# A change to a kernel

A Trainium2 kernel in Tile. Each change is traced through the code before it is run; then its result is given, and at the end why.

## The inputs

The reference program's inputs, by name, type and shape:

~~~text
x: float32 [16, 64, 64, 128]
L0_conv_wf0: float32 [128, 128]
L0_conv_uf0: float32 [128, 128]
L0_conv_bf0: float32 [128]
L0_conv_wf1: float32 [128, 128]
L0_conv_uf1: float32 [128, 128]
L0_conv_bf1: float32 [128]
L0_conv_wi: float32 [128, 128]
L0_conv_ui: float32 [128, 128]
L0_conv_bi: float32 [128]
L0_conv_wo: float32 [128, 128]
L0_conv_uo: float32 [128, 128]
L0_conv_bo: float32 [128]
L0_conv_wc: float32 [128, 128]
L0_conv_uc: float32 [128, 128]
L0_conv_bc: float32 [128]
L1_attn_gamma: float32 [128]
L1_attn_beta: float32 [128]
L1_attn_w_qkv: float32 [128, 384]
L1_attn_w_out: float32 [128, 128]
L1_attn_b_out: float32 [128]
L1_attn_conv_w: float32 [8, 1, 33, 1]
L1_ffn_W: float32 [128, 128]
L1_ffn_V: float32 [128, 128]
L1_ffn_gamma: float32 [128]
L1_ffn_beta: float32 [128]
~~~

## The kernel

This version passes the check below. Parts that the changes do not touch are left out, as marked.

~~~python
from contextlib import ExitStack
import concourse.bass as bass
import concourse.tile as tile
from concourse import bass_isa, mybir
from concourse.masks import make_identity
from concourse._compat import with_exitstack
F32 = mybir.dt.float32
AF = mybir.ActivationFunctionType
ALU = mybir.AluOpType
AX = mybir.AxisListType
PSUM = bass.MemoryType.PSUM
DRAM = bass.MemoryType.DRAM
P = 128
STEPS = 32
HALF = STEPS // 2
AHEAD = 7
PLACE = (0, 2, 1, 3, 2, 0, 3, 1)
EPS = 1e-5
def inv_std(nc, pool, out, var, mhalf, tag):
    p, n = var.shape
    ve = pool.tile([P, n], F32, tag=f"{tag}_ve", name=f"{tag}_ve")
    nc.gpsimd.tensor_scalar(ve[:p], var, EPS, None, ALU.add)
    nc.gpsimd.tensor_tensor(out, ve[:p], mhalf[:p, :n], ALU.pow)
def group_stats(nc, tc, x, ident, mhalf, gmean, grstd, aside):
    B, D0, D1, F = x.shape
    N = D0 * D1
    K = N // P
    GS = 4
    LAST = 2
    with ExitStack() as ctx:
        cp = ctx.enter_context(tc.tile_pool(name="gs_c", bufs=1))
        ld = ctx.enter_context(tc.tile_pool(name="gs_ld", bufs=12))
        sp = ctx.enter_context(tc.tile_pool(name="gs_s", bufs=2))
        ps = ctx.enter_context(tc.tile_pool(name="gs_ps", bufs=4, space=PSUM))
        ps1 = ctx.enter_context(tc.tile_pool(name="gs_ps1", bufs=1, space=PSUM))
        avg = cp.tile([P, P], F32, name="gs_avg")
# ... lines 37 to 44 left out
        def images(b0, b1):
            v = Images()
            v.b0, v.n, v.cols = b0, b1 - b0, slice(b0, b1)
            for name, w in (("mv", 2), ("dev", 1), ("ve", 1)):
                setattr(v, name, cp.tile([P, v.n, w], F32, name=f"gs_{name}{b0}"))
            return v
        def centre(v, copy, eng):
            mg = ps1.tile([P, B], F32, tag="mg", name="gs_mg")[:, : v.n]
            dev = v.dev[:, :, 0]
            nc.tensor.matmul(mg, avg, v.mv[:, :, 0], start=True, stop=True)
            copy(gmean[:, v.cols], mg)
            eng.tensor_tensor(dev, v.mv[:, :, 0], gmean[:, v.cols], ALU.subtract)
            eng.tensor_tensor(dev, dev, dev, ALU.mult)
            eng.tensor_tensor(dev, dev, v.mv[:, :, 1], ALU.add)
        def spread(v, copy):
            vg = ps1.tile([P, B], F32, tag="vg", name="gs_vg")[:, : v.n]
            ve = v.ve[:, :, 0]
            nc.tensor.matmul(vg, avg, v.dev[:, :, 0], start=True, stop=True)
            copy(ve, vg)
            nc.gpsimd.tensor_scalar(ve, ve, EPS, None, ALU.add)
            nc.gpsimd.tensor_tensor(grstd[:, v.cols], ve, mhalf[:, : v.n], ALU.pow)
        first, last = images(0, B - LAST), images(B - LAST, B)
        for b in range(B):
            v = first if b < last.b0 else last
            rows = x[b].rearrange("i j f -> (i j) f").rearrange("(p k) f -> p k f", k=K)
            st = sp.tile([P, K // 4, 6], F32, tag="st", name="gs_st")
            for q in range(K // 4):
                if q % 2 == 0:
                    xb = ld.tile([P, 8, F], F32, tag="xb", name="gs_xb")
                    nc.sync.dma_start(out=xb, in_=rows[:, 4 * q : 4 * q + 8, :])
                tp = ps.tile([P, 4, P], F32, tag="tp", name="gs_tp")
# ... lines 76 to 86 left out
def lstm_tiles(nc, cp, shape, w, u, bias):
    B, D0, F = shape
    S = 2
    HB = B // S
    KT = D0 * HB // P
    wt, ut, bt = [], [], []
    for g in range(5):
        a = cp.tile([P, P], F32, name=f"ls_w{g}")
        nc.scalar.dma_start(out=a, in_=w[g])
        wt.append(a)
        a = cp.tile([P, P], F32, name=f"ls_u{g}")
        nc.scalar.dma_start(out=a, in_=u[g])
        ut.append(a)
        a = cp.tile([P, 1], F32, name=f"ls_b{g}")
        nc.scalar.dma_start(out=a, in_=bias[g].rearrange("(p o) -> p o", o=1))
        bt.append(a)
    hs = [cp.tile([P, S, D0 + 1, HB], F32, name=f"ls_h{k}") for k in range(2)]
    cs = [cp.tile([P, S, D0 + 1, HB], F32, name=f"ls_cell{k}") for k in range(2)]
    for a in (*hs, *cs):
        nc.vector.memset(a, 0.0)
    xs = [cp.tile([P, KT, F], F32, name=f"ls_xt{k}") for k in range(AHEAD + 4)]
    for a in xs:
        nc.gpsimd.memset(a, 0.0)
    rows = [cp.tile([P, KT, 2 * F + 4], F32, name=f"ls_tt{k}") for k in range(7)]
    for a in rows:
        nc.vector.memset(a[:, :, F : F + 4], 1.0)
    moments = [cp.tile([P, KT, 2], F32, name=f"ls_mv{k}") for k in range(len(rows))]
    for a in moments:
        nc.vector.memset(a, 1.0)
    later = cp.tile([P, P // HB], F32, name="ls_later")
# ... lines 117 to 121 left out
def lstm_grid(nc, tc, x, fixed, stats, ident, mhalf, gmean, grstd, t1, acc):
    B, D0, D1, F = x.shape
    S = 2
    HB = B // S
    T = P // HB
    NC = D0 * HB
    KT = NC // P
    xv = x.rearrange("b i j f -> (i j) b f")
    tv = t1.rearrange("b n f -> n b f")
    with ExitStack() as ctx:
# ... lines 132 to 148 left out
            def part(a, first):
                return a[:, s0:s1, first : first + v.n].rearrange("p s c b -> p s (c b)")
# ... lines 151 to 159 left out
        def view(v, a):
            return a[:, v.off : v.off + v.cols].rearrange("p (s x) -> p s x", s=v.ns)
        def span(v, s, i, c):
            n = (v.hi - v.base) * HB
            return slice((s - v.s0) * n + (i - v.base) * HB, (s - v.s0) * n + (i - v.base + c) * HB)
        def inner(v, i, c):
            first = max(i, v.lo)
            r = v.d + (D1 - 1) * first
            return slice((first - i) * HB, c * HB), slice(r, r + (D1 - 1) * (i + c - first - 1) + 1, D1 - 1)
        def norm(v, a):
            return a[:, v.s0 * HB : v.s1 * HB].rearrange("p (s b) -> p s b", b=HB)[:, :, None, :].to_broadcast([P, v.ns, v.n, HB])
        def load(v, eng=nc.sync):
            for k, s, i, c in v.tiles:
                rows, cells = inner(v, i, c)
                eng.dma_start(out=v.xt[rows, k, :], in_=xv[cells, s * HB : s * HB + HB])
        def enter(vs):
            xp = ps_t.tile([P, NC], F32, tag="xp", name="ls_xp")
# ... lines 177 to 183 left out
            for v in vs:
                if v is v.first:
                    v.xn = wk.tile([P, NC], F32, tag="xn", name="ls_xn", bufs=4)
# ... lines 187 to 191 left out
        def add_states(v):
            v.hsum = wk.tile([P, NC], F32, tag="hsum", name="ls_hsum")[:, : v.cols].rearrange("p (s x) -> p s x", s=v.ns)
            nc.vector.tensor_add(v.hsum, v.hu, v.hl)
        def gate_x(v, g):
            v.z[g] = ps_z.tile([P, NC], F32, tag="z", name="ls_z")
            nc.tensor.matmul(v.z[g][:, : v.total], wt[g], v.xn[:, : v.total], start=True, stop=True)
        def gate_h(v, g):
            hin = (v.hu, v.hl)[g] if g < 2 else v.hsum
            z = v.first.z[g][:, v.off : v.off + v.cols]
            nc.tensor.matmul(view(v, v.first.z[g]), ut[g], hin, start=False, stop=True, skip_group_check=True)
            a = wk.tile([P, NC], F32, tag=f"g{g}", name=f"ls_g{g}", bufs=3)
            nc.scalar.activation(a[:, : v.cols], z, AF.Tanh if g == 4 else AF.Sigmoid, bias=bt[g])
            v.a[g] = a[:, : v.cols].rearrange("p (s x) -> p s x", s=v.ns)
        def turn(v):
            hq = ps_t.tile([P, KT, P], F32, tag="hq", name="ls_hq")
            for k, s, i, c in v.tiles:
                q = c * HB
                j = (i - v.base) * HB
                nc.tensor.transpose(hq[:q, k, :], v.rows_of[:, s - v.s0, j : j + q], ident)
            for q, k0, k1 in v.parts:
                nc.vector.tensor_add(v.tt[:q, k0:k1, 0:F], hq[:q, k0:k1, :], v.xt[:q, k0:k1, :])
        def measure(v):
            for k, s, i, c in v.tiles:
                q = c * HB
                st = sm.tile([P, 6], F32, tag="st", name="ls_st")
                nc.vector.bn_stats(st[:q], v.tt[:q, k, 0:F])
                nc.vector.bn_aggr(v.mv[:q, k, :], st[:q])
        def factors(v):
            k = len(v.tiles)
            mean, var = v.mv[:, 0:k, 0], v.mv[:, 0:k, 1]
            ve = sm.tile([P, 2, KT], F32, tag="ve", name="ls_ve")
# ... lines 223 to 233 left out
            v.nb = sm.tile([P, KT], F32, tag="nb", name="ls_nb")
            nc.gpsimd.tensor_scalar(v.tt[:, 0:k, F], mean, -1.0, None, ALU.mult)
            nc.gpsimd.tensor_tensor(v.nb[:, :k], v.tt[:, 0:k, F], v.tt[:, 0:k, F + 3], ALU.mult)
        def normalise(v):
            for k, s, i, c in v.tiles:
                q = c * HB
                nc.scalar.activation(
                    v.tt[:q, k, F + 4 :], v.tt[:q, k, 0:F], AF.Identity, bias=v.nb[:q, k : k + 1],
                    scale=v.tt[:q, k, F + 3 : F + 4],
                )
        def store(v):
            for k, s, i, c in v.tiles:
                rows, cells = inner(v, i, c)
                nc.sync.dma_start(out=tv[cells, s * HB : s * HB + HB], in_=v.tt[rows, k, :])
        def collect(v):
            for q, k0, k1 in v.parts:
                i = v.tiles[k0][2] // T
                a = acc[:q, v.s0 : v.s1, i : i + (k1 - k0) // v.ns, :]
                y = v.tt[:q, k0:k1, F + 4 :].rearrange("p (s t) f -> p s t f", s=v.ns)
                nc.vector.tensor_tensor(a, a, y, ALU.add)
# ... lines 254 to 280 left out
        def get(t):
            return units[t] if 0 <= t < len(units) else None
# ... lines 283 to 322 left out
        ):
            stats([lambda a=a: [load(v, nc.scalar) for v in units[a : min(a + 2, AHEAD)]] for a in range(0, AHEAD, 2)])
            wk = ctx.enter_context(tc.tile_pool(name="ls_wk", bufs=2, reuse_waits="tile"))
            sm = ctx.enter_context(tc.tile_pool(name="ls_sm", bufs=4, reuse_waits="tile"))
            ps_z = ctx.enter_context(tc.tile_pool(name="ls_psz", bufs=6, space=PSUM, reuse_waits="tile"))
            ps_t = ctx.enter_context(tc.tile_pool(name="ls_pst", bufs=1, space=PSUM, reuse_waits="tile"))
# ... lines 329 to 338 left out
def column(nc, pool, vec, name):
    a = pool.tile([P, 1], F32, name=name)
    nc.scalar.dma_start(out=a, in_=vec.rearrange("(p o) -> p o", o=1))
    return a
def head_mask(nc, pool, heads):
    mask = pool.tile([P, heads], F32, name="head_mask")
    nc.gpsimd.memset(mask, 1.0)
    dh = P // heads
    for base, sign in ((0, 1), (dh - 1, -1)):
        nc.gpsimd.affine_select(
            out=mask, in_=mask, compare_op=ALU.is_ge, fill=0.0, base=base,
            pattern=[[-dh * sign, heads]], channel_multiplier=sign,
        )
    return mask
def landmarks(nc, tc, acc, gamma, beta, wqkv, mask, ident, qm, km, pinvT):
    B, M = qm.shape[1], qm.shape[3]
    H = mask.shape[1]
    NP = H // 2
    ITERS = 6
    GI = 8
    NT = NP * B // GI
    FLIP = range(NT * 3 // 8)
    W = GI // 2
    E = P // NP
    halves = [slice(0, M), slice(M, P)]
    with ExitStack() as ctx:
        cp = ctx.enter_context(tc.tile_pool(name="lm_c", bufs=1))
        wk = ctx.enter_context(tc.tile_pool(name="lm_wk", bufs=4))
        ps = ctx.enter_context(tc.tile_pool(name="lm_ps", bufs=8, space=PSUM))
        def bank():
            return ps.tile([P, GI, M], F32, tag="bank", name="lm_bank")
        def wide(n):
            return [ps.tile([P, W, n], F32, tag="bank", name="lm_bank") for _ in range(2)]
        def tiles(name, n=NT):
            return [cp.tile([P, GI, M], F32, name=f"lm_{name}{k}") for k in range(n)]
        gm = cp.tile([P, 1], F32, name="lm_gm")
        nc.vector.tensor_scalar(gm, gamma, 1.0 / M, None, ALU.mult)
        side = cp.tile([P, 2], F32, name="lm_side")
        nc.vector.tensor_reduce(side, mask.rearrange("p (n j) -> p j n", j=2), AX.X, ALU.add)
        qside = cp.tile([P, 2], F32, name="lm_qside")
        nc.vector.tensor_scalar(qside, side, 0.25, None, ALU.mult)
        eye = cp.tile([P, M + 2], F32, name="lm_eye")
# ... lines 381 to 383 left out
        for v in (7.0, 15.0, 13.0):
            t = cp.tile([P, GI, M], F32, name=f"lm_eye{int(v)}")
            nc.vector.tensor_scalar(t, eye[:, None, 0:M].to_broadcast([P, GI, M]), v, None, ALU.mult)
            eyes.append(t)
        kl = cp.tile([P, B, M], F32, name="lm_kl")
        PZ = [cp.tile([P, GI, 2, M], F32, name=f"lm_pz{k}") for k in range(NT)]
        PP, X = ([a[:, :, i] for a in PZ] for i in range(2))
        XT, BD, A = (tiles(n) for n in ("xt", "b", "a"))
        PT = tiles("pt", len(FLIP))
        total = cp.tile([P, NT, GI], F32, name="lm_total")
        recip = cp.tile([P, NT, GI], F32, name="lm_recip")
        colmax = cp.tile([P, NT, 2], F32, name="lm_colmax")
        def images(w):
            return slice(w * GI, (w + 1) * GI)
        xl = [wk.tile([P, GI, M], F32, tag="xl", name="lm_xl") for w in range(B // GI)]
        def project_queries(w):
            q = bank()
            nc.tensor.matmul(q, wqkv[:, 0:P], xl[w], start=True, stop=True)
            for j in range(2):
                nc.scalar.activation(qm[:, images(w), j, :], q, AF.Copy, scale=qside[:, j : j + 1])
        def project_keys(w):
            k = bank()
            nc.tensor.matmul(k, wqkv[:, P : 2 * P], xl[w], start=True, stop=True)
            nc.vector.tensor_copy(kl[:, images(w)], k)
        def part_keys(w):
            for j in range(2):
                nc.gpsimd.tensor_scalar(km[:, images(w), j, :], kl[:, images(w)], side[:, j : j + 1], None, ALU.mult)
        def similarities(w):
            s = [bank() for n in range(NP)]
            for i in range(GI):
                for n in range(NP):
                    rows = slice(n * E, (n + 1) * E)
                    nc.tensor.matmul(
                        s[n][:, i, :], qm[rows, w * GI + i].rearrange("p j m -> p (j m)"), kl[rows, w * GI + i, :],
                        start=True, stop=True,
                    )
            return s
        def exponentials(k, s):
            mx = wk.tile([P, GI], F32, tag="mx", name="lm_mx")
            nc.vector.tensor_reduce(mx, s, AX.X, ALU.max)
            nc.vector.tensor_tensor(X[k], s, mx[:, :, None].to_broadcast([P, GI, M]), ALU.subtract)
            nc.scalar.activation(X[k], X[k], AF.Exp)
        def weights(k):
            nc.vector.tensor_reduce(total[:, k], X[k], AX.X, ALU.add)
            nc.vector.reciprocal(recip[:, k], total[:, k])
            nc.gpsimd.tensor_tensor(X[k], X[k], recip[:, k, :, None].to_broadcast([P, GI, M]), ALU.mult)
        def products(*blocks):
            for m in range(GI):
                for p, lhsT, rhs, across in blocks:
                    out = p[:, m] if not isinstance(p, list) else p[m // W][:, m % W].rearrange("p t m -> p (t m)")
                    for r in range(2):
                        nc.tensor.matmul(
                            out[halves[r ^ across]], lhsT[halves[r], m, :], rhs[halves[r], m], start=True, stop=True
                        )
        def turned(k):
            two = wide(M + 2)
            for m in range(GI):
                for r in halves:
                    nc.tensor.matmul(two[m // W][r, m % W, :], X[k][r, m, :], eye[r, :], start=True, stop=True)
            for i, p in enumerate(two):
                nc.scalar.copy(XT[k][:, i * W : (i + 1) * W], p[:, :, 0:M])
            return two
        def column_sums(k, two):
            for i, p in enumerate(two):
                nc.vector.tensor_reduce(colmax[:, k, i : i + 1], p[:, :, M], AX.X, ALU.max)
        def squares(k):
            sides = range(2 if k in FLIP else 1)
            ps_ = [bank() for i in sides]
            products(*[(ps_[i], XT[k], XT[k], i) for i in sides])
            for i in sides:
                nc.scalar.copy((PP, PT)[i][k], ps_[i])
        with tc.manual_schedule(
            engines={mybir.EngineType.PE, mybir.EngineType.DVE, mybir.EngineType.Activation, mybir.EngineType.Pool}
        ):
            for w in range(B // GI):
                p = ps.tile([P, W, P], F32, tag="bank", name="lm_bank")
# ... lines 460 to 482 left out
            top = cp.tile([P, 2], F32, name="lm_top")
# ... lines 484 to 489 left out
            zs = cp.tile([P, 3], F32, name="lm_zscale")
# ... lines 491 to 494 left out
            def eye_minus(out, i, p, it):
                nc.vector.scalar_tensor_tensor(out, p, zs[:, 1:2] if it == 0 else -1.0, eyes[i], ALU.mult, ALU.add)
            def fourth(out, p, it):
                nc.scalar.activation(out, p, AF.Copy, scale=zs[:, 2:3] if it == 0 else 0.25)
# ... lines 499 to 523 left out
            def give(k):
                w, n = divmod(k, NP)
                eng = (nc.sync, nc.gpsimd)[k % 2]
                eng.dma_start(out=pinvT[images(w), :, n * M : (n + 1) * M].rearrange("b p m -> p b m"), in_=X[k])
            F = list(FLIP)
            D = [k for k in range(NT) if k not in FLIP]
            def straight(op, k, it):
                return [(op, k, it, 0)]
            def flipped(op, k, it):
                return [(op, k, it, 1)]
            def both(k, it):
                return flipped("T", k, it) + straight("PZ", k, it)
            for it in range(ITERS):
# ... lines 537 to 543 left out
                half = [flipped("C", k, it) for k in F] + [flipped("E", k, it) for k in F[:2]]
                ends = [straight("Z" if last else "PZ", k, it) for k in D]
                slots += [a + b for a, b in zip(half, ends)]
                if last:
# ... lines 548 to 559 left out
def conv_lines(nc, pool, conv_w, dram):
    H, _, KS, _ = conv_w.shape
    T = 32
    W = T + KS - 1
    flat = dram.tile([H, T + W], F32, name="cb_flat")
    line = pool.tile([H, T + W], F32, name="cb_line")
# ... lines 566 to 568 left out
    tm = pool.tile([T, H, W], F32, name="cb_tm")
    nc.scalar.dma_start(out=tm, in_=bass.AP(tensor=flat.tensor, offset=flat.offset, ap=[[1, T], [T + W, H], [1, W]]))
    turn = pool.tile([T, T], F32, name="cb_turn")
# ... lines 572 to 576 left out
def conv_bands(nc, ps, tm, turn, bands):
    W, HH = tm.shape[2], bands.shape[1]
    t = ps.tile([P, HH, turn.shape[1]], F32, tag="t", name="cb_t")
    for h in range(tm.shape[1]):
        r = h // HH * W
        nc.tensor.matmul(t[r : r + W, h % HH, :], tm[:, h, :], turn, start=True, stop=True)
    nc.scalar.copy(bands, t)
def attention_tiles(nc, cp, sp, ps, dram, shape, values, conv_w, w_out, b_out, ffn_w, ident):
    N, F = shape
    H = conv_w.shape[0]
    M = P // 2
    DH = F // H
    C = 4
    NP = H // 2
    W2 = 2 * DH
    BF = mybir.dt.bfloat16
    tm, turn = conv_lines(nc, sp, conv_w, dram)
    bands = cp.tile([P, H // 2, W2], F32, name="bands")
    wo = cp.tile([P, F], F32, name="at_wo")
# ... lines 596 to 598 left out
    B = values.shape[0]
    none = sp.tile([DH, F], F32, name="at_none")
# ... lines 601 to 606 left out
    bo = cp.tile([P, F], F32, name="at_bo")
    nc.scalar.dma_start(out=bo, in_=b_out.rearrange("(o f) -> o f", o=1).to_broadcast([P, F]))
    wf = cp.tile([P, P], F32, name="at_wf")
    nc.scalar.dma_start(out=wf, in_=ffn_w)
    wfT = cp.tile([P, P], F32, name="at_wfT")
    ones = cp.tile([P, W2], F32, name="at_ones")
    nc.vector.memset(ones, 1.0)
    ones_b = cp.tile([P, P], BF, name="at_onesb")
    nc.vector.memset(ones_b, 1.0)
    split = cp.tile([P, NP, W2], F32, name="at_split")
    nc.vector.memset(split, 0.0)
    tops, gs = [], []
    for k in range(2):
        a = cp.tile([P, NP, W2, C], BF, name=f"at_top{k}")
        nc.vector.memset(a, 0.0)
        tops.append(a)
        a = cp.tile([P, NP, 2, DH], F32, name=f"at_g{k}")
# ... lines 624 to 626 left out
    pairs = cp.tile([P, 2, 6], F32, name="at_pairs")
    nc.gpsimd.tensor_tensor(pairs, quarters[:, 0:2], quarters[:, 2:4], ALU.add)
    six = cp.tile([P, 3, 2], F32, name="at_six")
    nc.gpsimd.tensor_tensor(six.rearrange("p k j -> p (k j)"), pairs[:, 0], pairs[:, 1], ALU.add)
    nth = cp.tile([P, 2], F32, name="at_nth")
    nc.gpsimd.tensor_tensor(nth, six[:, 0], six[:, 1], ALU.add)
    nc.gpsimd.tensor_tensor(nth, nth, six[:, 2], ALU.add)
    minus = cp.tile([P, 2, M], BF, name="at_minus")
    ident_b = cp.tile([P, P], BF, name="at_identb")
    def turn_weights():
        t = ps.tile([P, 2, P], F32, tag="t", name="fx_t")
        nc.tensor.transpose(t[:, 0, :], wf, ident)
        nc.scalar.copy(wfT, t[:, 0, :])
        nc.scalar.copy(ident_b, ident)
        nc.scalar.mul(minus, nth[:, :, None].to_broadcast([P, 2, M]), -1.0)
    jobs = [lambda: conv_bands(nc, ps, tm, turn, bands), turn_weights]
    return (bands, wo, bo, wfT, ones, ones_b, minus, ident_b, split, tops, gs), jobs
def load_rows(nc, pool, t1, b, g):
    F, GC = P, 4 * P
    a = pool.tile([P, GC // P, F], F32, tag="xh", name="at_xh", bufs=3)
    nc.sync.dma_start(out=a, in_=t1[b, g * GC : (g + 1) * GC, F + 4 :].rearrange("(k p) f -> p k f", p=P))
    return a
def attention(nc, tc, t1, gamma, beta, wqkv, ident, mhalf, fixed, xp, rows, qm, km, pinvT, vd, t2, wx, wx_stats, out):
    B, N, _ = t1.shape
    F = P
    M = km.shape[3]
    H = fixed[0].shape[1] * 2
    DH = F // H
    K = N // P
    C = 4
    Q = K // C
    NP = H // 2
    W2 = 2 * DH
    GC = C * P
    BF = mybir.dt.bfloat16
    with ExitStack() as ctx:
        big = ctx.enter_context(tc.tile_pool(name="at_big", bufs=2, reuse_waits="tile"))
        wk = ctx.enter_context(tc.tile_pool(name="at_wk", bufs=1, reuse_waits="tile"))
        sm = ctx.enter_context(tc.tile_pool(name="at_sm", bufs=2, reuse_waits="tile"))
        ps = ctx.enter_context(tc.tile_pool(name="at_ps", bufs=1, space=PSUM, reuse_waits="tile"))
        def bank(k, shape, dtype=F32):
            return ps.tile(shape, dtype, tag=f"bank{k}", name=f"at_bank{k}")
        def banks(*ks):
            return [bank(k, [P, GC]) for k in ks]
        def pair():
            return ps.tile([P, 2, GC], F32, tag="pair", name="at_pair")
        bands, wo, bo, wfT, ones, ones_b, minus, ident_b, split, tops, gs = fixed
        W = 2 * W2
        NB = GC // W2
        def quarter(n):
            return slice(n * W2, (n + 1) * W2)
        def half(j):
            return slice(j * M, (j + 1) * M)
# ... lines 680 to 683 left out
        def prepare(b):
            im = Image()
            im.b = b
            im.groups = []
            for g in range(Q):
                gr = Group()
                gr.im, gr.g = im, g
                gr.cols = slice(g * GC, (g + 1) * GC)
                im.groups.append(gr)
            return im
        def projected(im):
            im.qm = qm[:, im.b].rearrange("p j m -> p (j m)")
            im.mxq = sm.tile([P, NP, Q], F32, tag="mxq", name="at_mxq")
        def attended(im):
            im.km = km[:, im.b].rearrange("p j m -> p (j m)")
            im.PB = wk.tile([P, NP, M], F32, tag="pb", name="at_pb")
            nc.sync.dma_start(out=im.PB.rearrange("p n m -> p (n m)"), in_=pinvT[im.b])
        def load(gr):
            gr.xh = load_rows(nc, xp, t1, gr.im.b, gr.g)
        def load_sum(gr):
            gr.T = wk.tile([P, C, F + 4], F32, tag="T", name="at_T", bufs=4)
            nc.sync.dma_start(out=gr.T, in_=t1[gr.im.b, gr.cols, 0 : F + 4].rearrange("(k p) f -> p k f", p=P))
        def load_values(gr):
            gr.win = wk.tile([P, NB, F // 2], F32, tag="win", name="at_win", bufs=3)
            rows = vd[gr.im.b]
            for r in range(2):
                nc.sync.dma_start(
                    out=gr.win[half(r)],
                    in_=bass.AP(
                        tensor=rows.tensor, offset=rows.offset + gr.g * GC * F + r * (F // 2),
                        ap=[[F, W], [W2 * F, NB], [1, F // 2]],
                    ),
                )
        def carry_factors(gr):
            gr.nbt = nb = sm.tile([P, 2, C], F32, tag="nb", name="at_nb")
            nc.gpsimd.tensor_tensor(nb[:, 1], gr.T[:, :, F], gr.T[:, :, F + 2], ALU.mult)
            nc.gpsimd.tensor_scalar(nb[:, 0], gr.T[:, :, F + 2], 1.0, None, ALU.add)
        def carry(gr, c, eng):
            x, scale, bias = gr.T[:, c, 0:F], gr.nbt[:, 0, c : c + 1], gr.nbt[:, 1, c : c + 1]
            if eng is nc.scalar:
                nc.scalar.activation(x, x, AF.Identity, bias=bias, scale=scale)
            else:
                eng.tensor_scalar(x, x, scale, bias, ALU.mult, ALU.add)
        def carry_bias(gr):
            x = gr.T[:, :, 0:F]
            nc.gpsimd.tensor_tensor(x, x, bo[:, None, :].to_broadcast([P, C, F]), ALU.add)
        def turn(a, k):
            p = bank(k, [P, C, P])
            for c in range(C):
                nc.tensor.transpose(p[:, c, :], a[:, c, :], ident)
            return p.rearrange("p c n -> p (c n)")
        def turn_rows(gr):
            gr.px = turn(gr.xh, 0)
        def keep_rows(gr):
            gr.xT = wk.tile([P, GC], F32, tag="xT", name="at_xT")
            nc.scalar.activation(gr.xT, gr.px, AF.Identity, bias=beta, scale=gamma)
        def turn_output(gr):
            gr.pz = turn(gr.z, 1)
        def keep_output(gr):
            gr.zT = wk.tile([P, GC], F32, tag="zT", name="at_zT")
            nc.scalar.copy(gr.zT, gr.pz)
        def project_keys(gr):
            (gr.pk,) = banks(0)
            nc.tensor.matmul(gr.pk, wqkv[:, P : 2 * P], gr.xT, start=True, stop=True)
        def keep_keys(gr):
            gr.KT = big.tile([P, GC], F32, tag="KT", name="at_KT", bufs=Q + 1)
            nc.scalar.copy(gr.KT, gr.pk)
        def project_values(gr):
            (gr.pv,) = banks(1)
            for c in range(C):
                cs = slice(c * P, (c + 1) * P)
                nc.tensor.matmul(gr.pv[:, cs], gr.xT[:, cs], wqkv[:, 2 * P : 3 * P], start=True, stop=True)
        def keep_projected(gr):
            gr.V = big.tile([P, C, F], F32, tag="V", name="at_v", bufs=Q + 1)
            nc.scalar.copy(gr.V.rearrange("p c f -> p (c f)"), gr.pv)
            rows = vd[gr.im.b, DH + gr.g * GC : DH + (gr.g + 1) * GC, :]
            nc.sync.dma_start(out=rows.rearrange("(k p) f -> p k f", p=P), in_=gr.V)
        def project_queries(gr):
            (gr.pq,) = banks(5)
            nc.tensor.matmul(gr.pq, wqkv[:, 0:P], gr.xT, start=True, stop=True)
        def keep_queries(gr):
            gr.QT = big.tile([P, GC], F32, tag="QT", name="at_QT", bufs=2 * Q + 1)
            nc.scalar.mul(gr.QT, gr.pq, 0.25)
        def turn_split(im):
            r = bank(3, [P, P])
            nc.tensor.transpose(r, split.rearrange("p n s -> p (n s)"), ident)
            im.minus = wk.tile([P, P], BF, tag="minus", name="at_minus3")
            nc.scalar.copy(im.minus, r)
        def spread_values(im):
            g = bank(2, [P, NP, DH])
            for n in range(NP):
                for j in range(2):
                    nc.tensor.matmul(g[half(j), n], im.PB[half(j), n, :], im.AV[half(j), n], start=True, stop=True)
            im.G = gs[im.b % 2]
            nc.scalar.copy(im.G[:, :, 0, :], g)
        def greatest(gr):
            gr.s = banks(0, 1, 2, 3)
            for n in range(NP):
                nc.tensor.matmul(gr.s[n], gr.im.qm[quarter(n)], gr.KT[quarter(n)], start=True, stop=True)
        def keep_greatest(gr):
            for n in (3, 2, 1, 0):
                nc.vector.tensor_reduce(gr.im.mxq[:, n : n + 1, gr.g], gr.s[n], AX.X, ALU.max)
        def shift(im):
            mx = sm.tile([P, NP], F32, tag="mx", name="at_mx")
            nc.vector.tensor_reduce(mx, im.mxq, AX.X, ALU.max)
            part = sm.tile([P, NP], BF, tag="part", name="at_part")
            nc.gpsimd.tensor_scalar(part, mx, -1.0, None, ALU.mult)
            nc.gpsimd.tensor_copy(split[:, :, 0], part)
            nc.gpsimd.tensor_tensor(mx, mx, split[:, :, 0], ALU.add)
            part = sm.tile([P, NP], BF, tag="part", name="at_part")
            nc.gpsimd.tensor_scalar(part, mx, -1.0, None, ALU.mult)
            nc.gpsimd.tensor_copy(split[:, :, 1], part)
            nc.gpsimd.tensor_tensor(mx, mx, split[:, :, 1], ALU.add)
            nc.gpsimd.tensor_scalar(split[:, :, 2], mx, -1.0, None, ALU.mult)
        def sums(im):
            im.sums = sm.tile([P, P], F32, tag="sums", name="at_sums")
            im.total = wk.tile([P, NP, P], F32, tag="total", name="at_total", bufs=2)
        def weigh(gr):
            both = pair()
            s = (*banks(4, 5), both[:, 0], both[:, 1])
            im = gr.im
            for n in range(NP):
                nc.tensor.matmul(
                    s[n].rearrange("p (c m) -> p c m", c=C), ones_b[n * W2 : n * W2 + 3, :],
                    im.minus[n * W2 : n * W2 + 3, None, :].to_broadcast([3, C, P]), start=True, stop=False,
                )
            for c in range(C):
                for n in range(NP):
                    nc.tensor.matmul(
                        s[n][:, c * P : (c + 1) * P], gr.KT[quarter(n), c * P : (c + 1) * P],
                        im.qm[quarter(n)], start=False, stop=(c == C - 1),
                    )
            gr.s = s
        def weights(gr):
            gr.e = wk.tile([P, NP, C, P], F32, tag="e", name="at_e")
            for n in range(NP):
                nc.scalar.activation(gr.e[:, n].rearrange("p c m -> p (c m)"), gr.s[n], AF.Exp)
        def attend_values(gr, p):
            p = p[:, 0, 0:P]
            for c in range(C):
                for n in range(NP):
                    nc.tensor.matmul(
                        p[quarter(n)], gr.V[:, c, quarter(n)], gr.e[:, n, c, :],
                        start=(c == 0), stop=(c == C - 1), skip_group_check=True,
                    )
            gr.p = p
        def keep_values(gr):
            im, p = gr.im, gr.p
            if gr.g == 0:
                nc.vector.tensor_copy(im.sums, p)
            else:
                nc.vector.tensor_tensor(im.sums, p, im.sums, ALU.add)
        def add_weights(gr, cs, start=False):
            e, total = gr.e, gr.im.total
            if start:
                nc.gpsimd.tensor_tensor(total, e[:, :, cs[0], :], e[:, :, cs[1], :], ALU.add)
                cs = cs[2:]
            for c in cs:
                nc.gpsimd.tensor_tensor(total, total, e[:, :, c, :], ALU.add)
        def convolve(gr, p):
            at = p.rearrange("p k x -> p (k x)")[:, GC // 2 : GC // 2 * 3].rearrange("p (j x) -> p j x", j=2)
            for h in range(H):
                r, i = divmod(h, H // 2)
                nc.tensor.matmul(
                    at[quarter(PLACE[h]), h % 2], bands[half(r), i, :], gr.win[half(r), :, i * DH : (i + 1) * DH],
                    start=True, stop=True, skip_group_check=True,
                )
            gr.cv = at.rearrange("p j (k d) -> p j k d", d=DH)
        def gather(im):
            at = bank(2, [P, C, P])
            nc.tensor.transpose(at[:, 0, :], im.sums, ident)
            for n in range(NP):
                nc.tensor.matmul(at[:, 1, W2 * n : W2 * n + 2], im.total[:, n, :], ones[:, 0:2], start=True, stop=True)
            im.AV = sm.tile([P, NP, DH], F32, tag="av", name="at_av")
            rs = sm.tile([P, NP], F32, tag="rs", name="at_rs")
            nc.vector.reciprocal(rs, at[:, 1, :].rearrange("p (n c) -> p n c", n=NP)[:, :, 0])
            for j in range(2):
                rows = half(j)
                nc.vector.tensor_tensor(
                    im.AV[rows], at[rows, 0, :].rearrange("p (n j d) -> p n j d", n=NP, j=2)[:, :, j, :],
                    rs[rows, :, None].to_broadcast([M, NP, DH]), ALU.mult,
                )
        def compare(gr):
            gr.both = pair()
            gr.s = (*banks(4, 5), gr.both[:, 0], gr.both[:, 1])
            for c in range(C):
                for n in range(NP):
                    nc.tensor.matmul(
                        gr.s[n][:, c * P : (c + 1) * P], gr.QT[quarter(n), c * P : (c + 1) * P],
                        gr.im.km[quarter(n)], start=True, stop=True,
                    )
        def topmost(gr):
            gr.mx = sm.tile([P, NP, C, 2], F32, tag="cmx", name="at_cmx")
            for s, n, k in ((gr.s[1], 1, 1), (gr.both.rearrange("p n x -> p (n x)"), 2, 2), (gr.s[0], 0, 1)):
                nc.vector.tensor_reduce(
                    gr.mx[:, n : n + k].rearrange("p n c j -> p (n c j)"), s.rearrange("p (x m) -> p x m", m=M), AX.X, ALU.max
                )
        def part_top(gr):
            gr.top = top = tops[gr.g % 2]
            mx = gr.mx.rearrange("p n c j -> p n j c")
            nc.gpsimd.tensor_copy(top[:, :, 0:2], mx)
            nc.gpsimd.tensor_tensor(mx, mx, top[:, :, 0:2], ALU.subtract)
            nc.gpsimd.tensor_copy(top[:, :, 2:4], mx)
            nc.gpsimd.tensor_tensor(top[:, :, 4:6], mx, top[:, :, 2:4], ALU.subtract)
        def turn_top(gr):
            gr.pt = bank(2, [P, C, P], BF)
            for c in range(C):
                nc.tensor.transpose(gr.pt[:, c, :], gr.top[:, :, :, c].rearrange("p n s -> p (n s)"), ident_b)
        def keep_top(gr):
            gr.tT = wk.tile([P, GC], BF, tag="topT", name="at_topT")
            nc.scalar.copy(gr.tT, gr.pt.rearrange("p c n -> p (c n)"))
        def soften(gr):
            gr.s = banks(0, 1, 2, 3)
            m2 = minus.rearrange("p j m -> p (j m)")
            for n in range(NP):
                nc.tensor.matmul(gr.s[n], m2[quarter(n)], gr.tT[quarter(n)], start=True, stop=False)
            for n in range(NP):
                nc.tensor.matmul(gr.s[n], gr.im.km[quarter(n)], gr.QT[quarter(n)], start=False, stop=True)
        def softened(gr):
            gr.eT = wk.tile([P, NP, GC], F32, tag="eT", name="at_eT")
            for n in range(NP):
                nc.scalar.activation(gr.eT[:, n], gr.s[n], AF.Exp)
        def attend(gr):
            gr.o = banks(4, 5)
            for h in range(H):
                n, j = divmod(h, 2)
                nc.tensor.matmul(
                    gr.o[j][quarter(PLACE[h])], gr.im.G[half(j), n].rearrange("p t d -> p (t d)"), gr.eT[half(j), n, :],
                    start=True, stop=True,
                )
        def divide(gr):
            t = wk.tile([P, 2, NB, 2, DH], F32, tag="t", name="at_t")
            for j in (1, 0):
                nc.vector.transpose(t[:, j].rearrange("p k t d -> p (k t d)"), gr.o[j])
            r = sm.tile([P, 2, NB], F32, tag="r", name="at_r")
            nc.vector.reciprocal(r, t[:, :, :, 1, 0])
            gr.m = wk.tile([P, NB, 2, DH], F32, tag="m", name="at_m")
            nc.vector.tensor_tensor(
                gr.m.rearrange("p k j d -> p j k d"), t[:, :, :, 0, :], r[:, :, :, None].to_broadcast([P, 2, NB, DH]), ALU.mult
            )
        def add_convolved(gr):
            m = gr.m.rearrange("p k j d -> p j k d")
            nc.vector.tensor_tensor(m, gr.cv, m, ALU.add)
        def turn_attended(gr):
            gr.oT = wk.tile([P, GC], F32, tag="oT", name="at_oT")
            nc.vector.transpose(gr.oT, gr.m.rearrange("p k j d -> p (k j d)"))
        def output(gr):
            gr.po = bank(3, [P, C, F])
            for c in range(C):
                nc.tensor.matmul(gr.po[:, c, :], gr.oT[:, c * P : (c + 1) * P], wo, start=True, stop=True)
        def keep_sum(gr):
            gr.u = wk.tile([P, C, F], F32, tag="u", name="at_u", bufs=2)
            nc.vector.tensor_tensor(gr.u, gr.po, gr.T[:, :, 0:F], ALU.add)
            for a in (t2, out):
                nc.sync.dma_start(out=a[gr.im.b, gr.cols, :].rearrange("(k p) f -> p k f", p=P), in_=gr.u)
        def measure(gr):
            gr.mu = sm.tile([P, C, 2], F32, tag="mu", name="at_mu")
            for c in range(C):
                st = sm.tile([P, 6], F32, tag="st", name="at_st")
                nc.vector.bn_stats(st, gr.u[:, c, :])
                nc.vector.bn_aggr(gr.mu[:, c, :], st)
        def factors(gr):
            gr.r3 = r3 = sm.tile([P, C], F32, tag="r3", name="at_r3")
            inv_std(nc, sm, r3, gr.mu[:, :, 1], mhalf, "at3")
            gr.nb = nb = sm.tile([P, C], F32, tag="nb3", name="at_nb3")
            nc.gpsimd.tensor_tensor(nb, gr.mu[:, :, 0], r3, ALU.mult)
            nc.gpsimd.tensor_scalar(nb, nb, -1.0, None, ALU.mult)
        def normalise(gr):
            gr.z = wk.tile([P, C, F], F32, tag="z", name="at_z")
            for c in range(C):
                nc.scalar.activation(
                    gr.z[:, c, :], gr.u[:, c, :], AF.Identity, bias=gr.nb[:, c : c + 1], scale=gr.r3[:, c : c + 1]
                )
        def feed(gr):
            (gr.pf,) = banks(3)
            nc.tensor.matmul(gr.pf, wfT, gr.zT, start=True, stop=True)
        def keep_feed(gr):
            gr.fx = fx = wk.tile([P, GC], F32, tag="fx", name="at_fx")
            nc.scalar.copy(fx.rearrange("p (l c) -> p c l", l=STEPS), gr.pf.rearrange("p (c l) -> p c l", l=STEPS))
            nc.sync.dma_start(out=wx[gr.im.b, :, :, gr.g, :], in_=fx.rearrange("p (h x) -> p h x", h=2))
        def measure_feed(gr):
            nc.vector.bn_stats(wx_stats[:, gr.im.b * Q + gr.g, :], gr.fx)
        images = {b: prepare(b) for b in range(B)}
        def group(s):
            b, g = divmod(s, Q)
            return images[b].groups[g] if b in images else None
        def step(s):
            b, q = divmod(s, Q)
            new, after, mid, was = group(s), group(s + 1), group(s - Q), group(s - Q - 1)
            first, cur, third, fourth = (group(s - 2 * Q + d) for d in (1, 0, -1, -2))
            start = q == 0
            if first:
                compare(first)
            if cur:
                softened(cur)
            if fourth:
                measure(fourth)
            if new:
                project_keys(new)
            if was:
                add_weights(was, (2,))
            if start and mid:
                sums(mid.im)
            if new:
                project_values(new)
# ... lines 989 to 996 left out
            if start and was:
                gather(was.im)
            if start and mid:
                turn_split(mid.im)
            if new:
                keep_queries(new)
# ... lines 1003 to 1006 left out
            if fourth:
                normalise(fourth)
            if mid:
                weigh(mid)
            if new:
                keep_greatest(new)
            if first:
                part_top(first)
            if third:
                output(third)
            if mid:
                weights(mid)
            if first:
                carry(first, 3, nc.gpsimd)
# ... lines 1021 to 1028 left out
            if third:
                keep_sum(third)
            if cur:
                attend(cur)
            if fourth:
                keep_output(fourth)
            if mid:
                add_weights(mid, (3, 1, 0), mid.g == 0)
            both = pair() if cur or mid else None
            if cur:
                convolve(cur, both)
                divide(cur)
            if first:
                carry(first, 0, nc.scalar)
# ... lines 1043 to 1050 left out
            if after:
                keep_rows(after)
            if cur:
                add_convolved(cur)
            if mid:
                attend_values(mid, both)
                keep_values(mid)
            if first:
                soften(first)
                carry(first, 1, nc.scalar)
                carry_bias(first)
            if cur:
                turn_attended(cur)
            if fourth:
                measure_feed(fourth)
# ... lines 1066 to 1084 left out
def recurrence(nc, tc, wx, wx_stats, t2, ffn_v, gamma, beta, ident, mhalf, out):
    B, H = wx.shape[:2]
    N = t2.shape[1]
    L = STEPS
    CH = N // L
    C = 16
    G = CH // C
    S = 4
    NB = L // S
    GI = 2
    LANES = 4
    PARTS = 8
    WARM = 12
    AGREE = 2.0 ** -18
    NG = B // GI
    ALL = WARM + L
    APART = 9
    with ExitStack() as ctx:
        cp = ctx.enter_context(tc.tile_pool(name="rc_c", bufs=1))
        vT = cp.tile([P, P], F32, name="rc_vT")
        scale = cp.tile([P, 1], F32, name="rc_scale")
        shift = cp.tile([P, 1], F32, name="rc_shift")
        res = cp.tile([P, NG], F32, name="rc_res")
        with ExitStack() as fast:
            wp = fast.enter_context(tc.tile_pool(name="rc_wp", bufs=1))
            yp_ = fast.enter_context(tc.tile_pool(name="rc_yp", bufs=1))
            tp = fast.enter_context(tc.tile_pool(name="rc_tp", bufs=8))
            ps_z = fast.enter_context(tc.tile_pool(name="rc_psz", bufs=4, space=PSUM))
            ps_t = fast.enter_context(tc.tile_pool(name="rc_pst", bufs=4, space=PSUM))
            v = cp.tile([P, P], F32, name="rc_v")
            nc.sync.dma_start(out=v, in_=ffn_v)
            vp = ps_t.tile([P, 4, P], F32, tag="t", name="rc_t")
            nc.tensor.transpose(vp[:, 0, :], v, ident)
            nc.vector.tensor_copy(vT, vp[:, 0, :])
            mv = cp.tile([P, 2], F32, name="rc_mv")
# ... lines 1120 to 1126 left out
            def place(g):
                gr = Group()
                gr.g = g
                gr.images = slice(g * GI, (g + 1) * GI)
                gr.w, gr.ys = {}, {}
                gr.last = None
                return gr
            def load(gr, n):
                h, n = 1 - n // (PARTS // 2), n % (PARTS // 2)
                if n == 0:
                    gr.w[h] = wp.tile([P, GI, G, HALF, C], F32, tag=f"w{h}", name=f"rc_w{h}", bufs=(3, 5)[h])
                i, k = divmod(n, PARTS // 2 // GI)
                g = slice(k * G // 2, (k + 1) * G // 2)
                nc.sync.dma_start(
                    out=gr.w[h][:, i, g].rearrange("p g l c -> p (g l c)"),
                    in_=wx[gr.g * GI + i, :, h, g, :].rearrange("p g x -> p (g x)"),
                )
            def turn(gr, s):
                k, r = divmod(s, S)
                if r == 0:
                    gr.tt = tp.tile([P, GI, S, H], F32, tag="tt", name="rc_tt")
                yp = ps_t.tile([P, GI, 2, P], F32, tag="t", name="rc_t")
                for i in range(GI):
                    for j in range(2):
                        nc.tensor.transpose(yp[:, i, j, :], gr.ys[s + j][:, i, :], ident)
                nc.scalar.copy(gr.tt[:, :, r : r + 2, :], yp)
                if r == S - 2:
                    rows = out[gr.images].rearrange("b (c l) f -> c b l f", l=L)[:, :, k * S : (k + 1) * S, :]
                    nc.gpsimd.dma_start(out=rows, in_=gr.tt, accum_op=ALU.add)
            def product(gr):
                gr.z = None
                if gr.last is not None:
                    gr.z = ps_z.tile([P, GI, CH], F32, tag="z", name="rc_z")
                    nc.tensor.matmul(gr.z, vT, gr.last, start=True, stop=True)
            def state(gr, n):
                s = (n - WARM) % L
                w = gr.w[s // HALF][:, :, :, s % HALF, :]
                y = yp_.tile([P, GI, CH], F32, tag="y", name="rc_y", bufs=24)
# ... lines 1165 to 1172 left out
                if n == WARM - 1:
                    gr.last = gr.y0 = yp_.tile([P, GI, CH], F32, tag="y0", name="rc_y0", bufs=LANES)
# ... lines 1175 to 1179 left out
            def check(gr):
                d = yp_.tile([P, GI, CH - 1], F32, tag="d", name="rc_d")
                nc.vector.tensor_sub(d, gr.y0[:, :, 1:CH], gr.last[:, :, 0 : CH - 1])
                nc.vector.tensor_reduce(res[:, gr.g : gr.g + 1], d, AX.XY, ALU.max, apply_absolute_value=True)
            starts = [APART * (g % LANES) + (ALL + 1) * (g // LANES) for g in range(NG)]
            due = {(g, n): max(starts[g] - (10 if n < PARTS // 2 else 4) + n, 0) for g in range(NG) for n in range(PARTS)}
# ... lines 1186 to 1206 left out
        worst = cp.tile([P, 1], F32, name="rc_worst")
        nc.vector.tensor_reduce(worst, res, AX.X, ALU.max)
        nc.gpsimd.partition_all_reduce(worst, worst, P, bass_isa.ReduceOp.max)
        flag = cp.tile([P, 1], mybir.dt.int32, name="rc_flag")
# ... lines 1211 to 1214 left out
def in_order(nc, tc, wx, t2, vT, scale, shift, ident, out):
    B, H = wx.shape[:2]
    N = t2.shape[1]
    SB = 512 // B
    GC = wx.shape[4]
    wv = wx.rearrange("b p h g x -> p b h (g x)")
    with ExitStack() as ctx:
        cp = ctx.enter_context(tc.tile_pool(name="io_c", bufs=1))
        ld = ctx.enter_context(tc.tile_pool(name="io_ld", bufs=1))
        wk = ctx.enter_context(tc.tile_pool(name="io_wk", bufs=1))
        ps_z = ctx.enter_context(tc.tile_pool(name="io_psz", bufs=4, space=PSUM))
        ps_t = ctx.enter_context(tc.tile_pool(name="io_pst", bufs=2, space=PSUM))
        state = cp.tile([P, B], F32, name="io_state")
        nc.vector.memset(state, 0.0)
        with tc.For_i(0, N // 2, GC) as n0:
            wt = ld.tile([P, 2, B, HALF, 2 * GC // STEPS], F32, tag="wt", name="io_wt")
# ... lines 1231 to 1234 left out
            for k in range(2 * GC // P):
                tt = ld.tile([P, B, H], F32, tag="tt", name="io_tt")
                nc.gpsimd.dma_start(out=tt, in_=t2[:, bass.ds(n0 * 2 + k * P, P), :].rearrange("b t f -> t b f"))
                ws = wk.tile([P, P, B], F32, tag="ws", name="io_ws")
# ... lines 1239 to 1245 left out
                ys = wk.tile([P, P, B], F32, tag="ys", name="io_ys")
                last = state
                for s in range(0, P, SB):
                    z = ps_z.tile([P, SB, B], F32, tag="z", name="io_z")
# ... lines 1250 to 1255 left out
                for b in range(0, B, 4):
                    yp = ps_t.tile([P, 4, P], F32, tag="t", name="io_t")
# ... lines 1258 to 1261 left out
GATES = ("f0", "f1", "i", "o", "c")
_INS = (
# ... lines 1264 to 1268 left out
_OUTS = [((16, 64, 64, 128), "float32")]
@with_exitstack
def kernel_body(ctx: ExitStack, tc: tile.TileContext, ins: dict, out: bass.AP):
# ... lines 1272 to 1274 left out
    N = D0 * D1
    HEADS = ins["L1_attn_conv_w"].shape[0]
    const = ctx.enter_context(tc.tile_pool(name="const", bufs=1))
    dram = ctx.enter_context(tc.tile_pool(name="scratch", bufs=1, space=DRAM))
    ident = const.tile([P, P], F32, name="ident")
    make_identity(nc, ident)
    mhalf = const.tile([P, 32], F32, name="mhalf")
    nc.gpsimd.memset(mhalf, -0.5)
    mask = head_mask(nc, const, HEADS)
    wqkv = const.tile([P, 3 * P], F32, name="wqkv")
# ... lines 1285 to 1288 left out
    t1 = dram.tile([B, N, 2 * F + 4], F32, name="t1")
    t2 = dram.tile([B, N, F], F32, name="t2")
    wx = dram.tile([B, P, 2, N // 512, 256], F32, name="wx")
    pinvT = dram.tile([B, P, HEADS // 2 * D0], F32, name="pinvT")
    vd = dram.tile([B, N + F // HEADS * 2, F], F32, name="vd")
    wx_stats = const.tile([P, B * N // 512, 6], F32, name="wx_stats")
    with tc.tile_pool(name="at_c", bufs=1) as ac, tc.tile_pool(name="at_x", bufs=1) as xp, tc.tile_pool(
        name="lmk", bufs=1
    ) as lmk:
        qm = lmk.tile([P, B, 2, D0], F32, name="qm")
        km = lmk.tile([P, B, 2, D0], F32, name="km")
        with tc.tile_pool(name="first", bufs=1) as first:
            acc = first.tile([P, 2, D0 * B // 2 // P, F], F32, name="acc")
            gmean = first.tile([P, B], F32, name="gmean")
            grstd = first.tile([P, B], F32, name="grstd")
            lw = [[ins[f"L0_conv_{k}{g}"] for g in GATES] for k in "wub"]
            with tc.tile_pool(name="ls_c", bufs=1) as lc:
                start = ExitStack()
                cs = start.enter_context(tc.tile_pool(name="cb_s", bufs=1))
                cps = start.enter_context(tc.tile_pool(name="cb_ps", bufs=2, space=PSUM))
# ... lines 1309 to 1314 left out
                def stats(loads):
                    with start:
                        group_stats(nc, tc, x, ident, mhalf, gmean, grstd, jobs[:1] + loads + jobs[1:])
# ... lines 1318 to 1327 left out
def kernel(**inputs):
# ... lines 1329 to 1333 left out
    for name in _INS:
        a = _np.ascontiguousarray(inputs[name])
        arrays[f"in_{name}_dram"] = a
        args[name] = nc.dram_tensor(f"in_{name}_dram", a.shape, mybir.dt.from_np(a.dtype), kind="ExternalInput").ap()
    outs = [
        nc.dram_tensor(f"out_{i}_dram", shape, mybir.dt.from_np(_np.dtype(dtype)), kind="ExternalOutput").ap()
# ... lines 1340 to 1346 left out
~~~

## The check

Each version is built for the chip and then run in the instruction-level simulator with its race detector on. The run must end, and the outputs must be finite and agree with the reference within bounds. A version can fail by a data race, a semaphore race, a deadlock, NaN or inf, wrong values, a read of memory that it has not written, or a refusal by the build. The simulator fills memory that was never written with NaN and refuses most reads of bytes that still belong to an earlier tile. Tile gives a tile its slot at its first write; tiles of one tag take their slots in the order in which the code first writes them, while other ready work may be reordered; a deadlock over slots is found when the kernel is built.

## Change 1, to the kernel above

~~~diff
--- before.py
+++ after.py
@@ -818,8 +818,8 @@
             gr.e = wk.tile([P, NP, C, P], F32, tag="e", name="at_e")
             for n in range(NP):
                 nc.scalar.activation(gr.e[:, n].rearrange("p c m -> p (c m)"), gr.s[n], AF.Exp)
-        def attend_values(gr, p):
-            p = p[:, 0, 0:P]
+        def attend_values(gr):
+            p = bank(5, [P, P])
             for c in range(C):
                 for n in range(NP):
                     nc.tensor.matmul(
@@ -1034,9 +1034,8 @@
                 keep_output(fourth)
             if mid:
                 add_weights(mid, (3, 1, 0), mid.g == 0)
-            both = pair() if cur or mid else None
             if cur:
-                convolve(cur, both)
+                convolve(cur, pair())
                 divide(cur)
             if first:
                 carry(first, 0, nc.scalar)
@@ -1053,7 +1052,7 @@
             if cur:
                 add_convolved(cur)
             if mid:
-                attend_values(mid, both)
+                attend_values(mid)
                 keep_values(mid)
             if first:
                 soften(first)
~~~

### Trace

1. The hunks.
- Hunk 1: `attend_values` loses its argument `p`. Its output moves from `p[:, 0, 0:P]` of a `pair` tile to a new tile `bank(5, [P, P])`, tag `bank5`, pool `at_ps` (`bufs=1`).
- Hunk 2: the name `both` goes. `convolve` takes its own `pair()`, allocated only when `cur` exists.
- Hunk 3: the call becomes `attend_values(mid)`, followed as before by `keep_values(mid)`.

2. Space. `[P, P]` fp32 is 512 bytes a partition. Tag `bank5` is already sized by `banks(5)` at `[P, GC]`, 512 × 4 = 2048 bytes. Six `bank` tags plus two banks of `pair` still make 8 banks.

3. Order of `bank5` tiles within one step, which share one slot. `compare(first)` writes one, read by `topmost` as `gr.s[1]`. `project_queries` writes one, read by `keep_queries`. `weigh(mid)` writes one, read by `weights(mid)`. `attend(cur)` writes `gr.o[1]`, read in `divide(cur)`. The new tile comes last.

Does a reader of `gr.o[1]` stand after the new first write? Its only read is `nc.vector.transpose(t[:, j]..., gr.o[j])` in `divide(cur)`, traced before `attend_values(mid)`. `add_convolved` reads `gr.cv` (the `pair` tile) and `gr.m`. `soften` takes banks 0 to 3. So the earlier tile has no later reader. Lines 989 to 996, 1003 to 1006, 1021 to 1028, 1043 to 1050 and 1066 to 1084 are left out and are not judged.

4. Cycle over slots? The first matmul of `attend_values` now waits on the `divide` transpose of `gr.o[1]` on VectorE. That transpose needs `attend(cur)`, earlier on TensorE, and a slot of tag `t`, whose earlier readers lie in the previous step's `divide`. Neither depends on `attend_values`. The new tile is released by `keep_values`, called at once, before the next step's `compare` or `project_queries` writes `bank5`. Every new edge runs forward in code order.

5. Trips, with N = 4096, K = 32, Q = 8, B = 16. `mid = group(s - 8)` exists for s = 8 to 135. `cur = group(s - 16)` exists for s = 16 to 143.
- s = 8: `mid` without `cur`. The previous `bank5` tile is `weigh`'s `s[1]`, read by `weights(mid)`, whose output `gr.e` the new matmuls need anyway. No `pair()` is taken at this point and nothing names `both`. `g == 0`, so `tensor_copy(im.sums, p)` runs.
- s = 70: both exist, as in step 3. `mid.g = 62 % 8 = 6`, so `tensor_tensor(im.sums, p, im.sums, ALU.add)` runs, with one PSUM input.
- s = 135: last `mid`, b = 15, g = 7. For s = 136 to 143 only `convolve` and `add_convolved` use this `pair` tile.

6. Coverage. H = 8, NP = 4, DH = 16, W2 = 32. `p[quarter(n)]` covers partitions 32n to 32n + 31 and columns 0 to 127. `lhsT` is `[128, 32]`, `rhs` is `[128, 128]`. Four values of n fill 128 × 128, which is all that `keep_values` reads. No byte of the earlier tile is read.

7. Accumulation. At c = 0 each n has `start=True`; c = 1 to 3 add. Does n = 1's start clear n = 0's bits? The Trainium skill, "PSUM — Partial Sum Buffer", states that a first matmul clears the bits of the bank only on the quadrants it writes, and that groups in different quadrants are independent. Each n owns one quadrant, so four sums of four terms survive. Bits left in bank 5 by `attend` are cleared by the c = 0 matmuls.

8. Neighbours on TensorE. The same page warns against writes from different row tiles into one bank. All sixteen matmuls contract over 128 partitions and differ only in column tile. `attend` wrote bank 5 with `j = 1`, rows `half(1)`, but the slot wait on `divide` separates it from the new writes. The next step's `compare` writes `s[1]` from rows `quarter(1)` only after `keep_values` releases the slot.

9. The `pair` tile. `convolve` writes flat columns 256 to 767: j = 0 is columns 256 to 511 of the first bank, j = 1 is columns 0 to 255 of the second, each NB × DH = 16 × 16 wide. With `PLACE`, even h give quadrants 0, 1, 2, 3 and odd h give 2, 3, 0, 1, so `gr.cv` is fully written. The removed write covered columns 0 to 127, read only by `keep_values`. The wait that goes is that of `attend_values` behind `add_convolved` on the shared first bank; with separate banks it guards nothing. The next `pair()` still waits on `add_convolved`.

10. Weighing. Space is unchanged, coverage is complete, the accumulation groups are independent, and no printed line closes a cycle. The riskiest new access is the `start=True` write into bank 5 after `gr.o[1]`. It is closed by the transpose of `gr.o[j]` in `divide(cur)` standing before `attend_values(mid)`, with the single slot of `bank5` ordering them. The version should pass.

Verdict before the run: it passes the check (chance of passing: 90 in 100).

### Result

The version passed the check. It also gave the right result on a Trainium2 chip.

## Why change 1 passed

A near version failed with a data race:

~~~text
PsumBankConflict: PSUM bank conflict (core 0): PE WRITE(at_bank7_20344) and the earlier PE WRITE(at_bank7_20344) both use PSUM bank 7, partitions 64-95, and nothing orders them: the earlier instruction is PE instruction #7180 and engine PE is only synchronized with PE instructions through #7162. PSUM collision: two Tensor Engine matmuls from different row tiles (stationary operands at SBUF partitions 0 and 64, tiling mode 64x32) write the same PSUM bank quadrant (partitions 64-95 and 64-95) without ordering. The PE array runs different row tiles of one tiling mode concurrently; on trn2 this is NRT error 1004 (PSUM_COLLISION) at 4 or more fp32 columns per matmul and silently wrong sums at 1-2 [cut]
~~~

From that version to this one (the hunks that bear on the fault; 4 others are left out):

~~~diff
--- before.py
+++ after.py
@@ -669,4 +669,6 @@
         def banks(*ks):
             return [bank(k, [P, GC]) for k in ks]
+        def pair():
+            return ps.tile([P, 2, GC], F32, tag="pair", name="at_pair")
         bands, wo, bo, wfT, ones, ones_b, minus, ident_b, split, tops, gs = fixed
         W = 2 * W2
@@ -838,6 +841,6 @@
             for c in cs:
                 nc.gpsimd.tensor_tensor(total, total, e[:, :, c, :], ALU.add)
-        def convolve(gr):
-            at = bank(7, [P, 2, GC // 2])
+        def convolve(gr, p):
+            at = p.rearrange("p k x -> p (k x)")[:, GC // 2 : GC // 2 * 3].rearrange("p (j x) -> p j x", j=2)
             for h in range(H):
                 r, i = divmod(h, H // 2)
@@ -1032,5 +1036,5 @@
                 add_weights(mid, (3, 1, 0), mid.g == 0)
             if cur:
-                convolve(cur)
+                convolve(cur, pair())
                 divide(cur)
             if first:
~~~

The new tile `bank(5, [P, P])` shares one slot with `gr.o[1]`, whose only printed read is in `divide(cur)`, earlier in the code. Its matmuls use all 128 rows, one quadrant per `n`.

The fragile place is `convolve`, whose tile the change reallocates. There `bands[half(r), i, :]` selects two row tiles, at partitions 0 and 64. The message states the rule: unordered matmuls from different row tiles of one tiling mode may not write one bank quadrant. The Trainium skill, "PSUM — Partial Sum Buffer", measured the same.

In the near version `at = bank(7, [P, 2, GC // 2])` put both values of `h % 2` in one bank. `PLACE[1]` and `PLACE[4]` are both 2, with r = 0 and r = 1. That is partitions 64-95, likely the pair in the message.

Here `convolve(cur, pair())` still supplies two banks, and `[:, GC // 2 : GC // 2 * 3]` straddles them. Even h write quadrants 0, 1, 2, 3 of the first bank, and odd h write 2, 3, 0, 1 of the second. Each bank quadrant has one writer. The same slice protected the kernel before the change.

The page's vendor quotation is stricter than the message: it bars two row tiles from a whole bank. Both still share each bank here, and the chip run was right.

The trace in hindsight. Steps 3 and 4 decided it: `gr.o[1]` is read before `attend_values(mid)`, and the new slot waits follow code order. 

Step 9 had the right columns and quadrants but used them for coverage only. Step 8 tested the row-tile rule on bank 5 alone, so `convolve`, where the near version failed, was never tested against it.

The place of `project_queries` and `topmost` in step 3, and the previous `bank5` tile at s = 8 in step 5, rested on left-out lines. The pass settles that those lines close no cycle over slots.

To carry over. When a change reallocates the PSUM tile of matmuls whose stationary operands start at different partitions, list bank, quadrant, row tile and tiling mode for each matmul, and check that no bank quadrant gets two row tiles of one tiling mode unordered. When an output moves onto a one-slot tag, check that every read of the previous tile precedes the new first write.
